# A change to a kernel

A Trainium2 kernel in raw Bass. Each change is traced through the code before it is run; then its result is given, and at the end why.

## The inputs

From the reference program:

~~~python
kernel_name = 'mk_gps_d4_gnn_r16_1f8160'
~~~

The reference program's inputs, by name, type and shape:

~~~text
x: float32 [3125, 256]
src: int32 [50000]
dst: int32 [50000]
edge_weight: float32 [50000]
L0_gnn_W: float32 [256, 256]
L0_gnn_att_src: float32 [4, 64]
L0_gnn_att_dst: float32 [4, 64]
L0_gnn_bias: float32 [256]
L0_gnn_gamma: float32 [256]
L0_gnn_beta: float32 [256]
L0_mix_w_qkv: float32 [256, 768]
L0_mix_b_qkv: float32 [768]
L0_mix_kln_g: float32 [32]
L0_mix_kln_b: float32 [32]
L0_mix_vln_g: float32 [32]
L0_mix_vln_b: float32 [32]
L0_mix_w1: float32 [256, 256]
L0_mix_b1: float32 [256]
L0_mix_w2: float32 [256, 256]
L0_mix_b2: float32 [256]
L0_ffn_gate_w: float32 [256, 8]
L0_ffn_gate_b: float32 [8]
L0_ffn_W1: float32 [8, 256, 512]
L0_ffn_b1: float32 [8, 512]
L0_ffn_W2: float32 [8, 512, 256]
L0_ffn_b2: float32 [8, 256]
L1_gnn_c1_w1: float32 [256, 256]
L1_gnn_c1_b1: float32 [256]
L1_gnn_c1_w2: float32 [256, 256]
L1_gnn_c1_b2: float32 [256]
L1_gnn_c1_g: float32 [256]
L1_gnn_c1_b: float32 [256]
L1_gnn_bn1_g: float32 [256]
L1_gnn_bn1_b: float32 [256]
L1_gnn_c2_w1: float32 [256, 256]
L1_gnn_c2_b1: float32 [256]
L1_gnn_c2_w2: float32 [256, 256]
L1_gnn_c2_b2: float32 [256]
L1_gnn_c2_g: float32 [256]
L1_gnn_c2_b: float32 [256]
L1_gnn_bn2_g: float32 [256]
L1_gnn_bn2_b: float32 [256]
L1_mix_W_qkv: float32 [256, 384]
L1_mix_W_out: float32 [128, 256]
L1_mix_b_out: float32 [256]
L1_ffn_Wg: float32 [256, 8]
L1_ffn_bg: float32 [8]
L1_ffn_bias: float32 [8]
L1_ffn_W1: float32 [8, 256, 512]
L1_ffn_b1: float32 [8, 512]
L1_ffn_W2: float32 [8, 512, 256]
L1_ffn_b2: float32 [8, 256]
L2_gnn_W: float32 [256, 256]
L2_gnn_att_src: float32 [8, 32]
L2_gnn_att_dst: float32 [8, 32]
L2_gnn_bias: float32 [256]
L2_gnn_gamma: float32 [256]
L2_gnn_beta: float32 [256]
L2_mix_W_qkv: float32 [256, 768]
L2_mix_b_qkv: float32 [768]
L2_mix_W_out: float32 [256, 256]
L2_mix_b_out: float32 [256]
L2_ffn_attention_mask: float32 [8, 1, 1, 256]
L2_ffn_wr: float32 [256, 1]
L2_ffn_br: float32 [1]
L2_ffn_w1: float32 [256, 1024]
L2_ffn_b1: float32 [1024]
L2_ffn_w2: float32 [1024, 256]
L2_ffn_b2: float32 [256]
L3_gnn_W1: float32 [256, 512]
L3_gnn_b1: float32 [512]
L3_gnn_W2: float32 [512, 512]
L3_gnn_b2: float32 [512]
L3_gnn_W3: float32 [512, 256]
L3_gnn_b3: float32 [256]
L3_mix_wq: float32 [256, 256]
L3_mix_wk: float32 [256, 256]
L3_mix_wv: float32 [256, 256]
L3_mix_wo: float32 [256, 256]
L3_mix_bo: float32 [256]
L3_mix_ln_k_g: float32 [64]
L3_mix_ln_k_b: float32 [64]
L3_mix_ln_v_g: float32 [64]
L3_mix_ln_v_b: float32 [64]
L3_ffn_Wr: float32 [256, 8]
L3_ffn_br: float32 [8]
L3_ffn_ln_g: float32 [8, 256]
L3_ffn_ln_b: float32 [8, 256]
L3_ffn_W1: float32 [8, 256, 1024]
L3_ffn_b1: float32 [8, 1024]
L3_ffn_W2: float32 [8, 1024, 256]
L3_ffn_b2: float32 [8, 256]
~~~

## The kernel

This version passes the check below. Parts that the changes do not touch are left out, as marked.

~~~python
import numpy as np
import concourse.bass as bass
from concourse import mybir
from contextlib import ExitStack
F32 = mybir.dt.float32
BF16 = mybir.dt.bfloat16
U16 = mybir.dt.uint16
I32 = mybir.dt.int32
ALU = mybir.AluOpType
ACT = mybir.ActivationFunctionType
AX = mybir.AxisListType.X
N, D, E = 3125, 256, 50000
P, T = 125, 25
# ... lines 14 to 26 left out
    def put(self, name, *key, by=1):
        v = self.value[name] = self.value.get(name, 0) + by
        assert v < 32000, name
        if key:
            self.steps[key] = (name, v)
        return self.sem(name), by
    def land(self, name, *key):
        return self.put(name, *key, by=16)
    def of(self, *key):
        name, v = self.steps.get(key, ("none", 1))
        return self.sem(name), v
# ... lines 38 to 41 left out
        self.aps, self.where = aps, {}
# ... lines 43 to 47 left out
    def take(self, *key, lo=0, hi=8):
        n = self.n[lo, hi] = self.n.get((lo, hi), 0) + 1
        i = lo + n % (hi - lo)
        before, self.held[i], self.where[key] = self.held[i], key, i
        return self.aps[i], before
    def of(self, *key):
        return self.aps[self.where.get(key, 0)]
# ... lines 55 to 62 left out
def bcast(v, n, k=1):
    s = list(v.shape)
    return v.unsqueeze(k).broadcast_to(s[:k] + [n] + s[k:])
def rows(v, n):
    return v.rearrange("(t p) f -> p t f", p=n)
def program(nc, inp, out):
    ctx = ExitStack()
    book = Book(lambda name: ctx.enter_context(nc.semaphore(name)))
    put, land, of, last = book.put, book.land, book.of, book.last
    arena = ctx.enter_context(nc.sbuf_tensor("arena", [128, WORDS], F32))
    banks = Banks([ctx.enter_context(nc.psum_tensor(f"bank{i}", [128, 512], F32)) for i in range(8)])
    def at(off, *dims, p=P, dt=F32):
        n = int(np.prod(dims))
        words = n if dt in (F32, I32) else (n + 1) // 2
        assert off + words <= WORDS, (off, words)
        v = arena[0:p, off:off + words]
        if dt != F32:
            v = v.bitcast(dt)
            v = v[:, 0:n]
        if len(dims) == 2:
            v = v.rearrange("p (a b) -> p a b", a=dims[0])
        elif len(dims) == 3:
            v = v.rearrange("p (a b c) -> p a b c", a=dims[0], b=dims[1])
        return v
    def dd(name, shape, dt=F32):
        return nc.dram_tensor(name, shape, dt, kind="Internal").ap()
# ... lines 89 to 102 left out
    X = at(X0, T, D)
    XN = at(XN0, T, D)
    XT = at(S0, 2, N, p=128)
    ident = at(K0, 128, p=128)
    ones = at(K0 + 128, 128, p=128)
# ... lines 108 to 110 left out
    tri = at(K0 + 520, 125)
# ... lines 112 to 328 left out
        for ps, before in pair:
# ... lines 330 to 559 left out
    def l3_mix_act(e):
# ... lines 561 to 580 left out
        for ci, (n0, w) in enumerate(CH):
# ... lines 582 to 587 left out
            for k in range(2):
# ... lines 589 to 591 left out
                e.activation(m3rc[ci % 2][:, k, 0:w], banks.of(g, "r", ci, k)[:, 0:w], ACT.Copy).then_inc(
# ... lines 593 to 601 left out
    def l3_mix_dve(e):
        g = "m3"
        def spread(u):
# ... lines 605 to 607 left out
            e.tensor_reduce(s2, tv, AX, ALU.add).then_inc(*put("heads_v", g, "summed", u))
# ... lines 609 to 648 left out
    def l1_mix_pe(e):
# ... lines 650 to 663 left out
        for t in range(T):
# ... lines 665 to 670 left out
            e.transpose(ps[0:P, 0:128], m1kT[:, t * P:(t + 1) * P], ident[:, :]).then_inc(*put("mix_p", g + "k", "mm", t))
        yield 220
        ps, before = banks.take(g, "ctx", **HIGH)
# ... lines 674 to 706 left out
    def l1_mix_act(e):
        g = "m1"
        for ci, (n0, w) in enumerate(CH):
            e.wait_ge(*of(g, "kmm", ci))
            e.activation(m1kT[:, n0:n0 + w], banks.of(g, "kT", ci)[:, 0:w], ACT.Copy).then_inc(
                *put("mix_s", g, "kT", ci))
        e.wait_ge(*of("c1a", "table"))
        for t in range(T):
            e.wait_ge(*of(g + "v", "mm", t))
            e.activation(m1vN[:, t, :], banks.of(g + "v", "out", t)[0:P, 0:128], ACT.Copy).then_inc(
                *put("mix_s", g + "v", "out", t))
            if t == 8:
                e.wait_ge(*of(g, "max"))
                e.activation(m1kT, m1kT, ACT.Exp, bias=m1sm[:, 0:1], accum_out=m1sm[:, 1:2]).then_inc(
                    *put("mix_s", g, "exp"))
        for t in range(T):
            e.wait_ge(*of(g + "k", "mm", t))
            e.activation(m1kN[:, t, :], banks.of(g + "k", "out", t)[0:P, 0:128], ACT.Copy).then_inc(
                *put("mix_s", g + "k", "out", t))
        for ci, (n0, w) in enumerate(CH):
# ... lines 727 to 730 left out
            e.activation(m1qc[i][:, 0:w], banks.of(g, "q", ci)[:, 0:w], ACT.Copy).then_inc(*put("mix_s", g, "q", ci))
# ... lines 732 to 734 left out
            e.activation(m1oc[i][:, 0:w], banks.of(g, "o", ci)[:, 0:w], ACT.Copy).then_inc(*put("mix_s", g, "o", ci))
    def l1_mix_dve(e):
        g = "m1"
        for ci, (n0, w) in enumerate(CH):
            yield 8 * ci + 4
            e.wait_ge(*of(g, "kT", ci))
            e.tensor_reduce(m1sm[:, 4 + ci:5 + ci], m1kT[:, n0:n0 + w], AX, ALU.max).then_inc(*put("mix_v"))
        yield 60
        e.wait_ge(*last("mix_v"))
        e.tensor_reduce(m1sm[:, 0:1], m1sm[:, 4:4 + len(CH)], AX, ALU.max, negate=True).then_inc(*put("mix_v", g, "max"))
# ... lines 745 to 784 left out
    def l2_mix_sp(e):
        e.dma_start(m2W, mat(inp["L2_mix_W_qkv"])).then_inc(*land("mix_w"))
        e.dma_start(m2b, inp["L2_mix_b_qkv"][0:512].partition_broadcast(P)).then_inc(*land("mix_w"))
        e.dma_start(m2bv, inp["L2_mix_b_qkv"][512:768].partition_broadcast(128)).then_inc(*land("mix_w"))
# ... lines 789 to 791 left out
    def l2_mix_pe(e):
        g, acc = "m2", {}
        def keys(b):
# ... lines 795 to 801 left out
            for j in range(5):
# ... lines 803 to 812 left out
                e.matmul(acc[2][0:1, 0:D], ones[0:P, 0:1], m2sq[t % 5], start=(t == 0), stop=(t == T - 1)).then_inc(
# ... lines 814 to 867 left out
    def l2_mix_act(e):
        g = "m2"
        def keys(b):
            ts = range(5 * b, 5 * b + 5)
            for t in ts:
# ... lines 873 to 876 left out
                e.activation(m2v[:, t % 10, 0:D], banks.of(g + "v", "out", t)[0:P, 0:D], ACT.Copy).then_inc(
# ... lines 878 to 897 left out
        def queries(ci):
# ... lines 899 to 909 left out
            for j in range(n):
                yield c_q(ci) + 28 + j
                e.wait_ge(*last("mix_s"))
                e.activation(m2junk, q[j], ACT.Square, accum_out=ss[:, j:j + 1]).then_inc(*put("mix_s", g, "qsum", ci))
# ... lines 914 to 916 left out
            for j in range(n):
                yield c_q(ci) + 39 + j
                e.wait_ge(*of(g, "qscale", ci))
                e.activation(q[j], q[j], ACT.Copy, scale=sc[:, j:j + 1]).then_inc(*put("mix_s", g, "qn", n0 // P + j))
            for kk in range(2):
# ... lines 922 to 925 left out
                e.activation(m2qT[ci % 2][:, kk, 0:w], banks.of(g, "turned", ci, kk)[:, 0:w], ACT.Copy).then_inc(
# ... lines 927 to 935 left out
    def l2_mix_dve(e):
        g = "m2"
        def begin():
            yield 0
            e.memset(m2v[:, :, D], 1.0).then_inc(*put("mix_v", g, "ones"))
# ... lines 941 to 1038 left out
    def settle(e, ins, sem, *key):
        ins.then_inc(*put(sem, *key))
        e.wait_ge(*last(sem))
# ... lines 1042 to 1090 left out
    def moe_sp(e, m):
        g = m.g
        def begin():
            for t0 in range(0, T, 5):
                e.dma_start(rows(SUM[0:N, :], P)[:, t0:t0 + 5, :], X[:, t0:t0 + 5, :]).then_inc(*land("moe_z", g, "empty"))
        if m.affine:
            begin()
        for t0 in range(0, T, 5):
# ... lines 1099 to 1101 left out
            e.dma_start(rows(XNT[0:N, :], P)[:, t0:t0 + 5, :], XN[:, t0:t0 + 5, :]).then_inc(*land("moe_t", g, "table"))
# ... lines 1103 to 1119 left out
        for i, t0 in enumerate(range(0, T, 5)):
# ... lines 1121 to 1124 left out
            else:
                e.dma_start(X[:, t0:t0 + 5, :], rows(SUM[0:N, :], P)[:, t0:t0 + 5, :]).then_inc(
# ... lines 1127 to 1129 left out
    def moe_pool(e, m):
# ... lines 1131 to 1141 left out
        e.wait_ge(*of(g, "rows"))
# ... lines 1143 to 1154 left out
    def moe_pe(e, m):
        g = m.g
        e.wait_ge(*of(g, "picked"))
        for key, lhs in (("R", upper), ("TO", ones[0:P, 0:P])):
# ... lines 1159 to 1163 left out
        ps, before = banks.take(g, "rows_")
# ... lines 1165 to 1244 left out
    def moe_dve(e, m):
# ... lines 1246 to 1248 left out
        ps = banks.of(g, "logits")[0:P, 0:200].rearrange("p (t e) -> p t e", e=8)
# ... lines 1250 to 1284 left out
        for i in range(1, 8):
            settle(e, e.tensor_tensor(m.st[:, i:i + 1], m.st[:, i - 1:i], m.tl[:, i - 1:i], ALU.add), "moe_v")
        for i in range(1, 8):
            settle(e, e.scalar_tensor_tensor(out=m.ei, in0=kj, scalar=m.st[:, i:i + 1], in1=m.ei, op0=ALU.is_ge,
# ... lines 1289 to 1291 left out
        settle(e, e.scalar_tensor_tensor(out=m.R, in0=bcast(m.st, T), scalar=float(SLOTS), in1=m.R, op0=ALU.mult,
                                         op1=ALU.add), "moe_v")
        for i, pick in enumerate((m.sel, m.o1)):
            for v, dst in ((m.R, m.sl), (m.cw, m.wi)):
                settle(e, e.tensor_tensor(m.TM, pick, v, ALU.mult), "moe_v")
                settle(e, e.tensor_reduce(dst[:, i, :], m.TM, AX, ALU.add), "moe_v")
        settle(e, e.tensor_scalar(m.shi, m.sl, 1.0 / 128, -127.0 / 256, ALU.mult, ALU.add), "moe_v")
        settle(e, e.tensor_scalar(m.shi, m.shi, MAGIC, None, ALU.add), "moe_v")
        settle(e, e.tensor_scalar(m.shi, m.shi, MAGIC, None, ALU.subtract), "moe_v")
        settle(e, e.scalar_tensor_tensor(out=m.slo, in0=m.shi, scalar=-128.0, in1=m.sl, op0=ALU.mult, op1=ALU.add), "moe_v")
        shi, slo, wi = (v.rearrange("p i t -> p (i t)") for v in (m.shi, m.slo, m.wi))
        e.wait_ge(*of(g, "table"))
        e.tensor_tensor(m.lo1, bcast(iota128[0:P, :], 2 * T), bcast(slo, 128, 2), ALU.is_equal).then_inc(*put("moe_v"))
        e.tensor_tensor(m.hi1, bcast(iota128[0:P, 0:64], 2 * T), bcast(shi, 64, 2), ALU.is_equal).then_inc(*put("moe_v"))
# ... lines 1306 to 1312 left out
        for i in range(2):
            e.wait_ge(*last("moe_v"))
            settle(e, e.tensor_tensor(m.wrest, m.wrest if i else m.wi, m.wb[i], ALU.subtract), "moe_v")
            e.tensor_copy(m.wb[i + 1], m.wrest).then_inc(*put("moe_v"))
        ps = banks.of(g, "rows_")
        e.wait_ge(*of(g, "partmm", 1))
        e.tensor_scalar(m.rno, ps[:, 0:64], 1.0, None, ALU.subtract).then_inc(*put("moe_v"))
        e.wait_ge(*last("moe_v"))
        settle(e, e.scalar_tensor_tensor(out=m.rid, in0=ps[:, 64:128], scalar=float(P), in1=m.rno, op0=ALU.mult, op1=ALU.add),
               "moe_v")
# ... lines 1323 to 1325 left out
        settle(e, e.tensor_scalar(m.rid[:, 0:NT], second, float(N), 128.0, ALU.is_ge, ALU.mult), "moe_v")
        settle(e, e.tensor_tensor(second, second, m.rid[:, 0:NT], ALU.add), "moe_v")
        settle(e, e.tensor_copy(m.ridi, m.rno), "moe_v", g, "rows")
# ... lines 1329 to 1383 left out
    def l2_ffn_sp(e):
# ... lines 1385 to 1387 left out
        e.dma_start(f2row, row_of(0, 0, N).partition_broadcast(P)).then_inc(*land("row", "f2", "row"))
    def l2_ffn_pe(e):
        g = "f2"
        e.wait_ge(*of(g, "loads"))
        ps, before = banks.take(g, "wT")
# ... lines 1393 to 1395 left out
        e.transpose(ps[0:T, 0:P], f2wN, ident[0:P, 0:P]).then_inc(*put("half_p", g, "wTmm"))
# ... lines 1397 to 1426 left out
    def l2_ffn_dve(e):
# ... lines 1428 to 1437 left out
        for ci, (n0, w) in enumerate(CH):
            t0, t1 = n0 // P, (n0 + w) // P
            for t in range(t0, t1):
                sc, lo, hi = f2wN[:, t:t + 1], t * P, (t + 1) * P
                e.wait_ge(*last("half_v"))
                if t:
                    e.tensor_scalar(f2jk[:, 0:lo], f2row[:, 0:lo], sc, None, ALU.is_ge, ALU.add,
                                    accum_out=f2r[:, 0, t:t + 1]).then_inc(*put("half_v"))
                e.wait_ge(*last("half_v"))
                e.tensor_scalar(f2jk[:, lo:N], f2row[:, lo:N], sc, None, ALU.is_gt, ALU.add,
                                accum_out=f2r[:, 1, t:t + 1]).then_inc(*put("half_v"))
                e.wait_ge(*last("half_v"))
                e.scalar_tensor_tensor(out=f2jk[:, lo:hi], in0=f2row[:, lo:hi], scalar=sc, in1=tri, op0=ALU.is_equal,
                                       op1=ALU.mult, accum_out=f2r[:, 2, t:t + 1]).then_inc(*put("half_v"))
# ... lines 1452 to 1463 left out
                                       op1=ALU.add).then_inc(*put("half_v", g, "x", "done", t))
    KC = 416
    NB, PB = 400, 40
    ROWS = KC // 4
    eidx, edl, ew = at(Q0, KC, p=128, dt=I32), at(Q0 + 416, KC, p=128), at(Q0 + 832, KC, p=128)
    etid, etidi = at(Q0 + 1248, KC, p=128), at(Q0 + 1664, KC, p=128, dt=I32)
    efirst = at(Q0 + 2080, KC, p=128)
    sRf, sRb = at(Q0 + 2496, 512, p=ROWS), at(Q0 + 3008, 512, p=ROWS)
    sB = [at(Q0 + 3520 + ROWS * i, ROWS, p=8) for i in range(4)]
    ncnt, nempty, ndinv = at(Q0 + 3936, T), at(Q0 + 3961, T), at(Q0 + 3986, T)
    J128 = at(Q0 + 4011, 128, p=128)
    eTK = at(Q0 + 4139, KC, p=T, dt=BF16)
    iotaL, iotaP = at(Q0 + 4347, P, p=128), at(Q0 + 4472, 1, p=128)
    J104 = J128[0:ROWS, 128 - ROWS:128]
    VAL = at(42000, NB, 6, p=128)
    ADR = at(44400, NB, p=128, dt=I32)
    p0 = XN0
    pSI, pDI = at(p0, NB, dt=I32), at(p0 + 400, NB, dt=I32)
    pT, pL, pW = at(p0 + 800, NB), at(p0 + 1200, NB), at(p0 + 1600, NB)
    pSLOT, pC1 = at(p0 + 2500, NB), at(p0 + 2900, NB)
    pSLOT_K = at(p0 + 2500, KC, p=128)
# ... lines 1485 to 1503 stand in the diff
        e.iota(iotaL.bitcast(I32), pattern=[[1, P]], base=0, channel_multiplier=0).then_inc(*put("prep_g"))
        e.iota(iotaP.bitcast(I32), pattern=[[1, 1]], base=0, channel_multiplier=1).then_inc(*put("prep_g"))
        e.iota(ADR, pattern=[[SPARE, NB]], base=128 * KC - P, channel_multiplier=1).then_inc(*put("prep_g"))
        e.iota(etidi, pattern=[[1, KC]], base=0, channel_multiplier=0).then_inc(*put("prep_g", "p", "iotas"))
        e.memset(J128, 0.0).then_inc(*put("prep_g"))
# ... lines 1509 to 1521 stand in the diff
                e.wait_ge(*of("p", "moved", b - 8))
            e.indirect_dma_start(out=REC[:, :], out_offset=bass.IndirectOffsetOnAxis(ap=ADR[:, b:b + 1], axis=0),
                                 in_=VAL[:, b, :], in_offset=None).then_inc(*land("sort%d" % (b % 8), "p", "moved", b))
        for i in range(8):
            e.wait_ge(*of("p", "moved", NB - 1 - i))
    def edges_sp(e):
        e.dma_start(pDI, inp["dst"].rearrange("(p b) -> p b", b=NB)).then_inc(*land("edges", "p", "targets"))
        e.dma_start(pSI, inp["src"].rearrange("(p b) -> p b", b=NB)).then_inc(*land("edges"))
        e.dma_start(pW, inp["edge_weight"].rearrange("(p b) -> p b", b=NB)).then_inc(
            *land("edges", "p", "edges"))
        e.dma_start(X, rows(inp["x"], P)).then_inc(*land("x", "x"))
    def prep_sp(e):
# ... lines 1534 to 1559 stand in the diff
                e.wait_ge(*of("p", "lifts"))
            for q in range(4):
# ... lines 1562 to 1578 stand in the diff
        for n in range(NB // 2):
            i, r = n // 20, n % 20
# ... lines 1581 to 1587 stand in the diff
                               start=True, stop=True)
            ins.then_inc(*put("prep_p", "p", "pairsmm", n))
    def prep_act(e):
        for i in range(3):
# ... lines 1592 to 1636 stand in the diff
        for c, src in ((5, pDI), (2, pW), (0, pSI)):
# ... lines 1638 to 1654 stand in the diff
                e.wait_ge(*of("p", "histmm", c - 2))
            elif c == 0:
# ... lines 1657 to 1664 stand in the diff
        settle(e, e.tensor_scalar(pNCH, banks.of("p", "tot")[:, 0:T], 1.0 / 128, 127.0 / 256, ALU.mult, ALU.add), "prep_v",
               "p", "tot")
        settle(e, e.tensor_scalar(pNCH, pNCH, MAGIC, None, ALU.add), "prep_v")
        settle(e, e.tensor_scalar(pNCH, pNCH, MAGIC, None, ALU.subtract), "prep_v")
        settle(e, e.tensor_tensor_scan(pCS, ones[:, 0:T], pNCH, 0.0, ALU.mult, ALU.add), "prep_v")
        e.wait_ge(*of("p", "upmm"))
        settle(e, e.tensor_copy(pUP[0:P, :], banks.of("p", "up")[0:P, 0:T]), "prep_v", "p", "up")
# ... lines 1672 to 1728 stand in the diff
        settle(e, e.tensor_scalar(etid, pSLOT_K, pCS[:, 0:1], None, ALU.is_ge), "prep_v")
        for t in range(1, T - 1):
            settle(e, e.scalar_tensor_tensor(out=etid, in0=pSLOT_K, scalar=pCS[:, t:t + 1], in1=etid, op0=ALU.is_ge,
                                             op1=ALU.add), "prep_v")
        settle(e, e.tensor_scalar(eTK, etid[0:T, :], iotaP[0:T, :], None, ALU.is_equal), "prep_v", "p", "tiles")
    r0 = XN0
    rREC = at(r0, KC, 6, p=128)
    rDST, rPREV, rNEXT = (at(r0 + 2496 + 512 * i, 512, p=ROWS) for i in range(3))
    rROW = [at(r0 + 4032 + 256 * i, 512, p=ROWS, dt=BF16) for i in range(3)]
    rNEb = at(r0 + 4800, KC, p=128)
    rB = [at(r0 + 5216 + 8 * i, 8, p=ROWS) for i in range(4)]
    rEDGE = at(r0 + 5256, 2, p=1)
    def order_sp(e):
        e.dma_start(rREC.rearrange("p k c -> p (k c)"), REC[0:128 * KC, :].rearrange("(p k) c -> p (k c)", p=128)).then_inc(
            *land("order", "o", "rec"))
        e.wait_ge(*of("o", "edge"))
        e.dma_start(DSTR[:, 0:1], rEDGE[:, 0:1]).then_inc(*land("order_e"))
        e.dma_start(DSTR[:, 512 * ROWS + 1:512 * ROWS + 2], rEDGE[:, 1:2]).then_inc(*land("order_e"))
        e.wait_ge(*of("o", "row", 3))
        e.dma_start(DSTR[:, 1:512 * ROWS + 1].rearrange("o (r j) -> (o r) j", j=512), rDST).then_inc(
            *land("order_e", "o", "dst"))
# ... lines 1750 to 1753 left out
        for i, dst in enumerate((SLR, STR, DLR)):
            e.wait_ge(*of("o", "row", i))
            e.dma_start(dst, rROW[i]).then_inc(*land("order_r", "o", "rows"))
        e.wait_ge(*of("o", "rows"))
        e.wait_ge(*of("o", "near"))
    def order_pe(e):
        e.wait_ge(*of("o", "rec"))
        v = rREC.rearrange("p (r g) c -> p g r c", g=4)
        for i, c in enumerate((3, 4, 1, 5)):
# ... lines 1763 to 1765 left out
            for g in range(4):
                ins = e.transpose(ps[0:ROWS, g * 128:(g + 1) * 128], v[:, g, :, c], ident[:, :])
            ins.then_inc(*put("order_p", "o", "rowmm", i))
        for i, (key, src) in enumerate((("first", rPREV), ("neb", rNEXT))):
            ps, before = banks.take("o", key)
            if before:
                e.wait_ge(*of(*before))
            e.wait_ge(*of("o", key + "row"))
            for g in range(4):
                ins = e.transpose(ps[:, g * ROWS:(g + 1) * ROWS], src[:, g * 128:(g + 1) * 128], ident[0:ROWS, 0:ROWS])
            ins.then_inc(*put("order_p", "o", key + "mm"))
        ps, before = banks.take("o", "rb")
# ... lines 1778 to 1785 left out
        ps, before = banks.take("o", "ends2")
        if before:
            e.wait_ge(*of(*before))
        for i in range(4):
            ins = e.matmul(ps[0:8, i * ROWS:(i + 1) * ROWS], rB[i], ident[0:ROWS, 0:ROWS] if i < 2 else J104, start=True,
                           stop=True)
        ins.then_inc(*put("order_p", "o", "endsmm"))
    def order_act(e):
        for i in range(3):
            e.wait_ge(*of("o", "rowmm", i))
            e.activation(rROW[i], banks.of("o", "row", i)[0:ROWS, :], ACT.Copy).then_inc(*put("order_s", "o", "row", i))
    def order_dve(e):
# ... lines 1798 to 1803 left out
        e.wait_ge(*of("o", "rowmm", 3))
# ... lines 1805 to 1811 left out
        for key, dst in (("first", efirst), ("neb", rNEb)):
            e.wait_ge(*of("o", key + "mm"))
            e.tensor_copy(dst.rearrange("p (r g) -> p g r", g=4), banks.of("o", key)[:, 0:KC].rearrange(
                "p (g r) -> p g r", g=4)).then_inc(*put("order_v", "o", key))
        e.wait_ge(*of("o", "rbmm"))
        settle(e, e.tensor_scalar(sRb, banks.of("o", "rb")[0:ROWS, :], -BIG, None, ALU.mult), "order_v", "o", "rb")
        for i, src in enumerate((sRf, sRb)):
            e.tensor_copy(rB[2 * i], src[:, 0:1].broadcast_to([ROWS, 8])).then_inc(*put("order_v"))
            settle(e, e.tensor_reduce(rB[2 * i + 1][:, 0:1], src, AX, ALU.min), "order_v")
            settle(e, e.tensor_copy(rB[2 * i + 1][:, 1:8], rB[2 * i + 1][:, 0:1].broadcast_to([ROWS, 7])), "order_v", "o",
# ... lines 1822 to 1830 left out
    class Pass:
        def __init__(self, g, table, width, acc, ring, weight=None, factor=None, extra=None):
            self.g, self.table, self.width, self.acc0 = g, table, width, acc
            self.weight, self.factor, self.extra = weight, factor, extra
            self.heads = 0 if factor is None else factor.shape[2]
# ... lines 1836 to 1843 left out
    def pass_pool(e, m, ready=None):
        if ready:
            e.wait_ge(*of(*ready))
        for k in range(KC):
            if k >= RING:
                e.wait_ge(*of(m.g, "summed", k - RING))
            e.indirect_dma_start(out=m.G[k % RING][:, 0:m.width], out_offset=None, in_=m.table[:, :],
                                 in_offset=bass.IndirectOffsetOnAxis(ap=eidx[:, k:k + 1], axis=0)).then_inc(
                *land("pass_g%d" % (k % RING), m.g, "rows", k))
    def pass_pe(e, m, steps=None, room=None):
        upto = beside(steps)
        for k in range(KC):
# ... lines 1856 to 1859 left out
            e.wait_ge(*of(m.g, "onehot", k))
# ... lines 1861 to 1863 left out
            else:
                e.wait_ge(*of(m.g, "rows", k))
# ... lines 1866 to 1868 left out
    def pass_act(e, m, steps=None):
        upto = beside(steps)
        for k in range(KC):
# ... lines 1872 to 1874 left out
            e.activation(m.G[k % RING][:, m.width:m.full], m.extra[:, k, :], ACT.Copy).then_inc(
                *put("pass_s", m.g, "extra", k))
        upto(9 * KC)
    def pass_dve(e, m, steps=None):
        upto = beside(steps)
        offs = []
        def onehot(k):
            if k < KC:
                if k >= SRING:
                    e.wait_ge(*of(m.g, "summed", k - SRING))
                if m.weight is None:
                    ins = e.tensor_scalar(m.S[k % SRING], iotaL, edl[:, k:k + 1], None, ALU.is_equal)
                else:
                    ins = e.tensor_scalar(m.S[k % SRING], iotaL, edl[:, k:k + 1], m.weight[:, k:k + 1], ALU.is_equal,
                                          ALU.mult)
                ins.then_inc(*put("pass_v", m.g, "onehot", k))
        def weigh(k):
            c = m.width // m.heads
            v = m.G[k % RING][:, 0:m.width].rearrange("p (h c) -> p h c", c=c)
            e.wait_ge(*of(m.g, "rows", k))
            e.tensor_tensor(v, v, bcast(m.factor[:, k, :], c, 2), ALU.mult).then_inc(*put("pass_v", m.g, "weighed", k))
        def add(k):
            if k % 16 == 0:
                offs[:] = [0] * 16 if e is count else nc.values_load_multi_w_load_instructions(
# ... lines 1899 to 1906 left out
        onehot(0)
        onehot(1)
        lag = 2 if m.heads else 1
        for k in range(KC + lag):
            upto(k)
            onehot(k + 2)
# ... lines 1913 to 1918 left out
    class Gat:
        def __init__(self, g, pre, H, C, eps, ng, w0):
            self.g, self.pre, self.H, self.C, self.eps, self.looks = g, pre, H, C, eps, KC // 16 - ng
            self.table, self.terms = dd("TAB" + g, [N, H * (C + 1)]), dd("TERM" + g, [N, H])
# ... lines 1923 to 1965 left out
    def source_loads_sp(e, a):
        e.dma_start(a.W[:, :, 0:D], mat(inp[a.pre + "_W"])).then_inc(*land("gat_w"))
        for v, name in zip(a.att, ("_att_src", "_att_dst")):
            e.dma_start(v, inp[a.pre + name].rearrange("a b -> (a b)").partition_broadcast(128)).then_inc(
                *land("gat_w", a.g, "loads"))
    def source_sp(e, a):
        e.wait_ge(*of(a.g, "ones"))
        for t0 in range(0, T, 5):
            e.wait_ge(*of(a.g, "out", t0 + 4))
            e.wait_ge(*of(a.g, "out", t0 + 3))
            e.dma_start(rows(a.table, P)[:, t0:t0 + 5, :], a.h1[:, t0:t0 + 5].rearrange("p t h c -> p t (h c)")).then_inc(
                *land("gat_t", a.g, "table"))
        e.wait_ge(*of(a.g, "term"))
        e.dma_start(rows(a.terms, P), a.asT).then_inc(*land("gat_u", a.g, "terms"))
# ... lines 1980 to 1982 left out
    def source_act(e, a):
        for t in range(1, T, 2):
            e.wait_ge(*of(a.g, "mm", t))
            ps = banks.of(a.g, "out", t)[0:P, :]
            e.activation(a.h1[:, t, :, 0:a.C], ps[:, 0:D].rearrange("p (h c) -> p h c", c=a.C), ACT.Copy).then_inc(
                *put("gat_s"))
            e.activation(a.asad[:, :, :, t], ps[:, D:D + 2 * a.H].rearrange("p (a h) -> p a h", a=2), ACT.Copy).then_inc(
# ... lines 1990 to 1996 left out
    def source_dve(e, a):
        e.memset(a.h1[:, :, :, a.C], 1.0).then_inc(*put("gat_v", a.g, "ones"))
# ... lines 1999 to 2008 left out
        settle(e, e.scalar_tensor_tensor(out=a.slN, in0=a.slN, scalar=0.2, in1=a.slN, op0=ALU.mult, op1=ALU.max), "gat_v")
# ... lines 2010 to 2017 left out
    def logits_sp(e, a):
        for n, i in enumerate(a.order):
# ... lines 2020 to 2025 left out
            for j, src in enumerate((SLR, DLR, STR)):
                if i >= a.looks and j != 1:
                    continue
                e.dma_start(a.pieces[n % 3][j], src.rearrange("r j -> (r j)")[i * 2048:(i + 1) * 2048].partition_broadcast(
                    (P, P, T)[j])).then_inc(*land("logit_p%d" % (n % 3), a.g, "piece", i))
# ... lines 2031 to 2082 left out
    def spread_act(e, a):
        H = a.H
        for n in range(6 * H):
            if n % 2:
                e.wait_ge(*of(a.g, "adxmm", n))
                e.activation(a.adx[:, n, :], banks.of(a.g, "adx", n)[0:P, 0:KC], ACT.Copy).then_inc(
                    *put("logit_s", a.g, "adx", n))
    def spread_dve(e, a):
# ... lines 2091 to 2097 left out
        for s in range(3):
            e.tensor_copy(a.as3[s], (a.hi, a.mid, a.lo)[s][0].rearrange("p h t -> p (h t)")).then_inc(*put("logit_v"))
# ... lines 2100 to 2110 left out
    def logits_dve(e, a):
        H, HT = a.H, a.H * T
        per = 512 // HT - (1 if H == 4 else 0)
        def hots(n):
            if n < KC // 16:
                i = a.order[n]
                e.wait_ge(*of(a.g, "piece", i))
# ... lines 2118 to 2143 left out
        settle(e, e.scalar_tensor_tensor(out=a.as_, in0=a.as_, scalar=0.2, in1=a.as_, op0=ALU.mult, op1=ALU.max), "logit_v")
        settle(e, e.tensor_tensor(a.ex, a.as_, a.ds_[:, :, H:2 * H], ALU.max), "logit_v", a.g, "logits")
    def largest_pe(e, a):
        H = a.H
        e.wait_ge(*of(a.g, "logits"))
        for h in range(H):
            v = a.ex[:, :, h].rearrange("p (r g) -> p g r", g=4)
            for i in range(2):
# ... lines 2152 to 2159 left out
                ins.then_inc(*put("big_p", a.g, "rowmm", i, h))
        for i in range(2):
# ... lines 2162 to 2165 left out
            e.matmul(ps[0:H, 0:ROWS], a.ends[i], J104 if i else ident[0:ROWS, 0:ROWS], start=True, stop=True).then_inc(
# ... lines 2167 to 2171 left out
            e.transpose(ps[0:ROWS, 0:H], a.endT[2 * i], ident[0:H, 0:H]).then_inc(*put("big_p", a.g, "inmm", i))
# ... lines 2173 to 2195 left out
    def largest_act(e, a):
        for h in range(a.H):
            e.wait_ge(*of(a.g, "rowmm", 1, h))
            e.activation(a.F[1][:, h, :], banks.of(a.g, "row", 1, h)[0:ROWS, :], ACT.Copy).then_inc(
                *put("big_s", a.g, "row", 1, h))
        for h in range(a.H):
            e.wait_ge(*of(a.g, "colmm", 1, h))
            e.activation(a.back[:, h, :], banks.of(a.g, "col", 1, h)[:, 0:KC], ACT.Copy).then_inc(
# ... lines 2204 to 2206 left out
    def largest_dve(e, a):
        H = a.H
        for h in range(H):
            e.wait_ge(*of(a.g, "rowmm", 0, h))
            e.tensor_copy(a.F[0][:, h, :], banks.of(a.g, "row", 0, h)[0:ROWS, :]).then_inc(*put("big_v", a.g, "row", 0, h))
        def scan(i):
            for h in range(H):
                ins = e.tensor_tensor_scan(a.F[i][:, h, :], (sRf, sRb)[i], a.F[i][:, h, :], -BIG, ALU.add, ALU.max)
            return ins
# ... lines 2216 to 2247 left out
        e.tensor_tensor(a.ex, a.as_, a.fm, ALU.subtract).then_inc(*put("big_v", a.g, "less"))
# ... lines 2249 to 2251 left out
    def rows_sp(e, a, free=None):
# ... lines 2253 to 2255 left out
        for t0 in range(0, T, 5):
            e.dma_start(a.h1[:, t0:t0 + 5].rearrange("p t h c -> p t (h c)"), rows(a.table, P)[:, t0:t0 + 5, :]).then_inc(
# ... lines 2258 to 2276 left out
        settle(e, e.scalar_tensor_tensor(out=den, in0=v[:, :, :, C], scalar=a.eps, in1=exs, op0=ALU.add, op1=ALU.add),
               "join_v")
# ... lines 2279 to 2320 left out
    def table_sp(e, g, table, src, done):
        for t0 in range(0, T, 5):
            for t in range(t0, t0 + 5):
                e.wait_ge(*of(*done(t)))
            e.dma_start(rows(table, P)[:, t0:t0 + 5, :], src[:, t0:t0 + 5, :]).then_inc(*land("table", g, "table"))
# ... lines 2326 to 2391 left out
    def conv_act(e, g, bb):
# ... lines 2393 to 2398 left out
        for ci, (n0, w) in enumerate(CH):
# ... lines 2400 to 2402 left out
            e.activation(c1ag[ci % 2][:, 1, 0:w], banks.of(g, "turned", ci, 1)[:, 0:w], ACT.Copy).then_inc(
# ... lines 2404 to 2530 left out
    def scaled_act(e, g, dst, f):
        for t in range(1, T, 2):
            e.wait_ge(*of(g, "mm", t))
            e.activation(dst[:, t, :], banks.of(g, "out", t)[0:P, 0:f], ACT.Copy, scale=ndinv[:, t:t + 1]).then_inc(
# ... lines 2535 to 2582 left out
    def l3_gnn_act(e):
        l3_mix_act(e)
        for ci, (n0, w) in enumerate(CH):
# ... lines 2586 to 2588 left out
            e.activation(d3ag[ci % 2][:, 1, 0:w], banks.of("d3a", "turned", ci, 1)[:, 0:w], ACT.Copy).then_inc(
# ... lines 2590 to 2882 left out
    count = Count()
    for step in (tensor_program, scalar_program, vector_program, gpsimd_program, sync_program):
# ... lines 2885 to 2921 left out
        elif name in _DERIVED:
# ... lines 2923 to 2934 left out
def kernel(**inputs):
# ... lines 2936 to 2939 left out
    aps = {n: nc.dram_tensor(n, a.shape, mybir.dt.from_np(a.dtype), kind="ExternalInput").ap()
# ... lines 2941 to 2945 left out
~~~

## The check

Each version is built for the chip and then run in the instruction-level simulator with its race detector on. The run must end, and the outputs must be finite and agree with the reference within bounds. A version can fail by a data race, a semaphore race, a deadlock, NaN or inf, wrong values, a read of memory that it has not written, or a refusal by the build. The simulator fills memory that was never written with NaN and refuses most reads of bytes that still belong to an earlier tile.

## Change 1, to the kernel above

~~~diff
--- before.py
+++ after.py
@@ -1485,19 +1485,23 @@
     pCS, pNCH, pTOT, pUP, pBASE = (at(p0 + 3600 + 32 * i, T, p=128) for i in range(5))
     pROW = [at(p0 + 4056 + 250 * i, 4, 125, p=100, dt=BF16) for i in range(3)]
     pCT, pNS = at(p0 + 2500, NB), at(p0 + 2900, NB)
-    pSEL = [at(p0 + 4600 + 1000 * i, 20, 2 * T) for i in range(2)]
+    pONES = at(p0 + 4806, 4, 125, p=100, dt=BF16)
+    pHC = [at(p0 + 5060 + 250 * i, 500, dt=BF16) for i in range(2)]
+    pIDB = at(p0 + 5560, P, dt=BF16)
+    pS0 = at(p0 + 5640, T, PB + 1, dt=BF16)
     pST = at(p0 + 6600, NB, T, dt=BF16)
     pX = [at(p0 + 11600 + 3500 * i, PB, 2 * T + P, p=128, dt=BF16) for i in range(2)]
-    pLR = at(p0 + 18600, PB, P, dt=BF16)
-    pHB = at(p0 + 21600, T, NB + 1)
+    pLR = [at(p0 + 18600 + 1250 * i, 20, P, dt=BF16) for i in range(2)]
+    pHB = [at(p0 + 21390 + 1025 * i, T, PB + 1) for i in range(NB // PB)]
     pSL = [at(p0 + 31640 + 1250 * i, 20, P, dt=BF16) for i in range(2)]
     pZ = [at(p0 + 31640 - 31640 * i, PB, P, p=128, dt=BF16) for i in range(2)]
     pPAD = at(p0 + 31640, KC, 6, p=128)
     pRANK = at(41300, NB)
     pJK = [at(41700 + 63 * i, P, dt=BF16) for i in range(4)]
+    pJS = [at(40600 + 25 * i, 2, T, dt=BF16) for i in range(4)]
     SPARE = 128 - P
     REC = dd("REC", [128 * KC + SPARE * NB, 6])
-    LROW, LIFT = dd("LROW", [NB, P], BF16), dd("LIFT", [3, NB, P], BF16)
+    LROW, LIFT = dd("LROW", [NB, P], BF16), dd("LIFT", [5, NB, P], BF16)
     SLR, STR, DLR = (dd(n, [ROWS, 512], BF16) for n in ("SLR", "STR", "DLR"))
     DSTR = dd("DSTR", [1, 512 * ROWS + 2])
     def prep_pool(e):
@@ -1509,13 +1513,13 @@
         e.wait_ge(*last("prep_g"))
         e.affine_select(out=J128, in_=J128, compare_op=ALU.not_equal, fill=1.0, base=-127, pattern=[[1, 128]],
                         channel_multiplier=1).then_inc(*put("prep_g", "p", "J"))
-        e.wait_ge(*of("p", "count"))
-        for z in pZ:
+        e.memset(pONES, 1.0).then_inc(*put("prep_g", "p", "one"))
+        for x in pX:
             e.wait_ge(*last("prep_g"))
-            e.memset(z[96:128], 1.0).then_inc(*put("prep_g", "p", "lifted"))
+            e.memset(x[96:128, :, 0:2 * T], 0.0).then_inc(*put("prep_g", "p", "blank"))
         for b in range(NB):
-            if b % PB == 0:
-                e.wait_ge(*of("p", "address", b // PB))
+            if b % 20 == 0:
+                e.wait_ge(*of("p", "address", b // 20))
                 if b == 0:
                     e.wait_ge(*of("p", "padded"))
             if b > 7:
@@ -1534,26 +1538,33 @@
         e.wait_ge(*of("p", "pad"))
         e.dma_start(REC[0:128 * KC, :].rearrange("(p k) c -> p (k c)", p=128), pPAD.rearrange("p k c -> p (k c)")).then_inc(
             *land("prep_pad", "p", "padded"))
-        for i, dsts in enumerate(((LROW,), (LIFT[1],), (LIFT[0], LIFT[2]))):
+        e.wait_ge(*of("p", "one"))
+        e.dma_start(LIFT[2].rearrange("(q r) c -> r q c", r=100), pONES).then_inc(*land("prep_rows", "p", "rows"))
+        for i, dsts in enumerate(((LROW,), (LIFT[1], LIFT[3]), (LIFT[0], LIFT[4]))):
             e.wait_ge(*of("p", "rowout", i))
             for dst in dsts:
                 e.dma_start(dst.rearrange("(q r) c -> r q c", r=100), pROW[i]).then_inc(*land("prep_rows", "p", "rows"))
         e.wait_ge(*of("p", "rows"))
-        e.wait_ge(*of("p", "lifted"))
-        for i in range(NB // PB):
-            if i:
-                e.wait_ge(*of("p", "onehot", i - 1))
-            if i > 1:
-                e.wait_ge(*of("p", "pairsmm", 20 * i - 21))
-            e.dma_start(pLR, LROW[i * PB:(i + 1) * PB, :].partition_broadcast(P)).then_inc(*land("prep_b"))
-            e.dma_start(pZ[i % 2][P:P + 2], LIFT[0:2, i * PB:(i + 1) * PB, :]).then_inc(*land("prep_b"))
-            e.dma_start(pX[i % 2][P + 1:P + 3, :, 2 * T:], LIFT[1:3, i * PB:(i + 1) * PB, :]).then_inc(
-                *land("prep_b", "p", "piece", i))
+        e.wait_ge(*of("p", "blank"))
+        for j in range(NB // 20):
+            i, r = j // 2, j % 2
+            if j > 1:
+                e.wait_ge(*of("p", "onehot", j - 2))
+            if r == 0:
+                bs = slice(i * PB, (i + 1) * PB)
+                if i == 0:
+                    e.wait_ge(*of("p", "histmm", NB // 20 - 1))
+                elif i > 1:
+                    e.wait_ge(*of("p", "pairsmm", 20 * i - 21))
+                e.dma_start(pZ[i % 2][P:P + 3], LIFT[0:3, bs, :]).then_inc(*land("prep_b"))
+                e.dma_start(pX[i % 2][P:P + 3, :, 2 * T:], LIFT[2:5, bs, :]).then_inc(*land("prep_b"))
+            e.dma_start(pLR[r], LROW[j * 20:(j + 1) * 20, :].partition_broadcast(P)).then_inc(
+                *land("prep_b", "p", "piece", j))
         e.wait_ge(*of("x"))
     def prep_pe(e):
         e.wait_ge(*of("p", "tl"))
         for i, src in enumerate((pL, pCT, pNS)):
-            ps, before = banks.take("p", "rowout", i)
+            ps, before = banks.take("p", "rowout", i, lo=0, hi=7)
             if before:
                 e.wait_ge(*of(*before))
             if i:
@@ -1562,17 +1573,27 @@
                 ins = e.transpose(ps[0:100, q * 125:(q + 1) * 125], src[:, q * 100:(q + 1) * 100], ident[0:P, 0:P])
             ins.then_inc(*put("prep_p", "p", "rowmm", i))
         e.wait_ge(*of("p", "st"))
+        all_, before = banks.take("p", "count", lo=7, hi=8)
+        if before:
+            e.wait_ge(*of(*before))
+        def count(c):
+            e.wait_ge(*of("p", "small", c))
+            e.matmul(all_[0:P, 0:500], pIDB, pHC[c % 2], start=(c == 0), stop=(c == NB // 20 - 1)).then_inc(
+                *put("prep_p", "p", "countmm", c))
         for c in range(NB // 20):
-            ps, before = banks.take("p", "hist", c)
+            ps, before = banks.take("p", "hist", c, lo=0, hi=7)
             if before:
                 e.wait_ge(*of(*before))
             e.wait_ge(*of("p", "sl", c))
             for j in range(20):
                 ins = e.matmul(ps[0:P, j * T:(j + 1) * T], pSL[c % 2][:, j, :], pST[:, c * 20 + j, :], start=True, stop=True)
             ins.then_inc(*put("prep_p", "p", "histmm", c))
+            if c:
+                count(c - 1)
+        count(NB // 20 - 1)
         e.wait_ge(*of("p", "count"))
         for key, lhs in (("tot", ones[0:P, :]), ("up", upper)):
-            ps, before = banks.take("p", key)
+            ps, before = banks.take("p", key, lo=0, hi=7)
             if before:
                 e.wait_ge(*of(*before))
             e.matmul(ps[0:lhs.shape[1], 0:T], lhs, ncnt, start=True, stop=True).then_inc(*put("prep_p", "p", key + "mm"))
@@ -1581,7 +1602,7 @@
             if r == 0:
                 e.wait_ge(*of("p", "lo", i))
             if n > 7:
-                e.wait_ge(*of("p", "picked", n - 8))
+                e.wait_ge(*of("p", "pairs", n - 8))
             for j in range(2):
                 b = 2 * r + j
                 ins = e.matmul(banks.aps[n % 8][0:P, 175 * j:175 * j + 175], pZ[i % 2][:, b, :], pX[i % 2][:, b, :],
@@ -1592,45 +1613,34 @@
             e.wait_ge(*of("p", "rowmm", i))
             e.activation(pROW[i].rearrange("p q c -> p (q c)"), banks.of("p", "rowout", i)[0:100, 0:500], ACT.Copy).then_inc(
                 *put("prep_s", "p", "rowout", i))
+        e.activation(pIDB, ident[0:P, 0:P], ACT.Copy).then_inc(*put("prep_s"))
         for c in range(NB // 20):
             e.wait_ge(*of("p", "histmm", c))
-            if c == 0:
-                e.wait_ge(*of("p", "hb"))
-            e.activation(pHB[:, :, 1 + c * 20:21 + c * 20], banks.of("p", "hist", c)[0:P, 0:500].rearrange(
-                "p (j t) -> p t j", t=T), ACT.Copy).then_inc(*put("prep_s", "p", "hist", c))
+            if c > 1:
+                e.wait_ge(*of("p", "countmm", c - 2))
+            h = banks.of("p", "hist", c)[0:P, 0:500]
+            e.activation(pHC[c % 2], h, ACT.Copy).then_inc(*put("prep_s", "p", "small", c))
+            e.activation(pHB[c // 2][:, :, 1 + c % 2 * 20:21 + c % 2 * 20], h.rearrange("p (j t) -> p t j", t=T), ACT.Copy).then_inc(
+                *put("prep_s", "p", "hist", c))
         e.wait_ge(*of("p", "deg"))
         e.activation(ndinv, ndinv, ACT.Sqrt).then_inc(*put("prep_s", "p", "root"))
-        def high(i):
-            if i < NB // PB:
-                if i > 1:
-                    e.wait_ge(*of("p", "pairsmm", 20 * i - 21))
-                e.activation(pX[i % 2][0:P, :, 0:T], pHB[:, :, i * PB:(i + 1) * PB].rearrange("p t b -> p b t"), ACT.Copy
-                             ).then_inc(*put("prep_s", "p", "hi", i))
-        e.wait_ge(*of("p", "bases"))
-        high(0)
-        for n in range(NB // 2):
-            i, r = n // 20, n % 20
-            if r == 2:
-                high(i + 1)
-            e.wait_ge(*of("p", "pairs", n))
-            if n > 19 and r % 10 == 0:
-                e.wait_ge(*of("p", "chosen", n // 10 - 2))
-            e.activation(pSEL[n // 10 % 2][:, 2 * (n % 10):2 * (n % 10) + 2, :],
-                         banks.aps[n % 8][0:P, 0:350].rearrange("p (j c) -> p j c", c=175)[:, :, 0:2 * T], ACT.Copy
-                         ).then_inc(*put("prep_s", "p", "picked", n))
+        for i in range(NB // PB):
+            e.wait_ge(*of("p", "scan", i))
+            if i > 1:
+                e.wait_ge(*of("p", "pairsmm", 20 * i - 21))
+            e.activation(pX[i % 2][0:P, :, 0:T], pHB[i][:, :, 0:PB].rearrange("p t b -> p b t"), ACT.Copy
+                         ).then_inc(*put("prep_s", "p", "hi", i))
     def prep_dve(e):
         for v in (iotaL, iotaP):
             e.wait_ge(*of("p", "iotas"))
             settle(e, e.tensor_copy(v, v.bitcast(I32)), "prep_v")
         e.tensor_copy(etid, etidi).then_inc(*put("prep_v"))
-        e.memset(pHB[:, :, 0], 0.0).then_inc(*put("prep_v", "p", "hb"))
         e.memset(pPAD, 0.0).then_inc(*put("prep_v"))
         e.memset(VAL, 0.0).then_inc(*put("prep_v"))
         e.memset(pRANK, 0.0).then_inc(*put("prep_v"))
-        for x in pX:
-            e.memset(x[96:128, :, 0:2 * T], 0.0).then_inc(*put("prep_v"))
-            e.memset(x[96:128, :, 2 * T:], 1.0).then_inc(*put("prep_v"))
+        e.memset(pS0, 1.0).then_inc(*put("prep_v"))
         e.wait_ge(*last("prep_v"))
+        e.memset(pS0[:, :, 0], 0.0).then_inc(*put("prep_v"))
         e.memset(pPAD[:, :, 1], -1.0).then_inc(*put("prep_v"))
         e.memset(pPAD[:, :, 5], -1.0).then_inc(*put("prep_v", "p", "pad"))
         e.wait_ge(*of("p", "edges"))
@@ -1638,17 +1648,16 @@
             ins = e.tensor_copy(VAL[0:P, :, c], src)
             ins.then_inc(*put("prep_v"))
         e.wait_ge(*last("prep_v"))
-        for val, t, l in ((VAL[0:P, :, 5], pT, pL), (VAL[0:P, :, 0], VAL[0:P, :, 4], VAL[0:P, :, 3])):
+        def split(val, t, l, key):
             settle(e, e.tensor_scalar(t, val, 0.008, -0.496, ALU.mult, ALU.add), "prep_v")
             settle(e, e.tensor_scalar(t, t, MAGIC, None, ALU.add), "prep_v")
             settle(e, e.tensor_scalar(t, t, MAGIC, None, ALU.subtract), "prep_v")
             settle(e, e.scalar_tensor_tensor(out=l, in0=t, scalar=-125.0, in1=val, op0=ALU.mult, op1=ALU.add), "prep_v",
-                   "p", "tl" if t is pT else "sltl")
-            if t is pT:
-                settle(e, e.tensor_scalar(pCT, pT, -12.0, None, ALU.add), "prep_v")
-                settle(e, e.scalar_tensor_tensor(out=pNS, in0=pCT, scalar=-0.5, in1=pCT, op0=ALU.mult, op1=ALU.mult),
-                       "prep_v", "p", "lifts")
-        e.tensor_copy(VAL[0:P, :, 1], pL).then_inc(*put("prep_v"))
+                   "p", key)
+        split(VAL[0:P, :, 5], pT, pL, "tl")
+        settle(e, e.tensor_scalar(pCT, pT, -12.0, None, ALU.add), "prep_v")
+        settle(e, e.scalar_tensor_tensor(out=pNS, in0=pCT, scalar=-0.5, in1=pCT, op0=ALU.mult, op1=ALU.mult),
+               "prep_v", "p", "lifts")
         e.tensor_tensor(pST, bcast(iotaL[0:P, 0:T], NB), bcast(pT, T, 2), ALU.is_equal).then_inc(*put("prep_v", "p", "st"))
         for c in range(NB // 20):
             if c > 1:
@@ -1657,8 +1666,36 @@
                 e.wait_ge(*of("p", "padded"))
             e.tensor_tensor(pSL[c % 2], bcast(iotaL[0:P, :], 20), bcast(pL[:, c * 20:(c + 1) * 20], P, 2),
                             ALU.is_equal).then_inc(*put("prep_v", "p", "sl", c))
+        split(VAL[0:P, :, 0], VAL[0:P, :, 4], VAL[0:P, :, 3], "sltl")
+        e.tensor_copy(VAL[0:P, :, 1], pL).then_inc(*put("prep_v"))
+        e.wait_ge(*of("p", "rowmm", 2))
+        e.memset(pSLOT, 0.0).then_inc(*put("prep_v"))
+        def onehot(j):
+            i, r = j // 2, j % 2
+            if i < NB // PB:
+                e.wait_ge(*of("p", "piece", j))
+                if i > 1:
+                    e.wait_ge(*of("p", "pairsmm", 20 * i - 21))
+                bs = slice(20 * r, 20 * r + 20)
+                e.tensor_scalar(pX[i % 2][0:P, bs, 2 * T:], pLR[r], iotaP[0:P, :], None, ALU.is_equal).then_inc(*put("prep_v"))
+                e.tensor_scalar(pZ[i % 2][0:P, bs, :], pLR[r], iotaP[0:P, :], None, ALU.is_equal).then_inc(
+                    *put("prep_v", "p", "onehot", j))
+        def scan(i):
+            if i < NB // PB:
+                v = pHB[i].rearrange("p t b -> p (t b)")
+                settle(e, e.tensor_copy(pHB[i][:, :, 0], pHB[i - 1][:, :, PB] if i else pBASE[0:P, :]), "prep_v")
+                settle(e, e.tensor_tensor_scan(v, pS0.rearrange("p t b -> p (t b)"), v, 0.0, ALU.mult, ALU.add), "prep_v",
+                       "p", "scan", i)
+        def low(i):
+            if i < NB // PB:
+                x = pX[i % 2]
+                e.wait_ge(*of("p", "hi", i))
+                e.tensor_tensor(x[0:P, :, T:2 * T], pHB[i][:, :, 0:PB].rearrange("p t b -> p b t"),
+                                x[0:P, :, 0:T], ALU.subtract).then_inc(*put("prep_v", "p", "lo", i))
         e.wait_ge(*of("p", "hist", NB // 20 - 1))
-        settle(e, e.tensor_reduce(ncnt, pHB[:, :, 1:NB + 1], AX, ALU.add), "prep_v", "p", "count")
+        e.wait_ge(*of("p", "countmm", NB // 20 - 1))
+        settle(e, e.tensor_reduce(ncnt, banks.of("p", "count")[0:P, 0:500].rearrange("p (j t) -> p t j", t=T), AX, ALU.add),
+               "prep_v", "p", "count")
         e.tensor_scalar(nempty, ncnt, 0.0, None, ALU.is_equal).then_inc(*put("prep_v"))
         e.tensor_scalar(ndinv, ncnt, 1.0, None, ALU.add).then_inc(*put("prep_v", "p", "deg"))
         e.wait_ge(*of("p", "totmm"))
@@ -1672,57 +1709,40 @@
         settle(e, e.tensor_tensor(pTOT, pCS, pNCH, ALU.subtract), "prep_v")
         settle(e, e.scalar_tensor_tensor(out=pBASE[0:P, :], in0=pTOT[0:P, :], scalar=128.0, in1=pUP[0:P, :], op0=ALU.mult,
                                          op1=ALU.add), "prep_v")
-        for t in range(T):
-            ins = e.tensor_tensor_scan(pHB[:, t, 0:NB], ones[0:P, 0:1].broadcast_to([P, NB]), pHB[:, t, 0:NB],
-                                       pBASE[0:P, t:t + 1], ALU.mult, ALU.add)
-        settle(e, ins, "prep_v", "p", "bases")
-        def onehots(i, step):
-            if i < NB // PB:
-                x = pX[i % 2]
-                if step == 0:
-                    e.wait_ge(*of("p", "piece", i))
-                    if i > 1:
-                        e.wait_ge(*of("p", "pairsmm", 20 * i - 21))
-                    e.tensor_scalar(x[0:P, :, 2 * T:], pLR, iotaP[0:P, :], None, ALU.is_equal).then_inc(*put("prep_v"))
-                elif step == 1:
-                    e.tensor_scalar(pZ[i % 2][0:P], pLR, iotaP[0:P, :], None, ALU.is_equal).then_inc(
-                        *put("prep_v", "p", "onehot", i))
-                else:
-                    e.wait_ge(*of("p", "hi", i))
-                    e.tensor_tensor(x[0:P, :, T:2 * T], pHB[:, :, i * PB:(i + 1) * PB].rearrange("p t b -> p b t"),
-                                    x[0:P, :, 0:T], ALU.subtract).then_inc(*put("prep_v", "p", "lo", i))
-        for step in range(3):
-            onehots(0, step)
+        scan(0)
+        onehot(0)
+        onehot(1)
+        low(0)
         for n in range(NB // 2):
             i, r = n // 20, n % 20
-            if r in (4, 7, 12):
-                onehots(i + 1, (4, 7, 12).index(r))
+            if r == 0:
+                scan(i + 1)
+            elif r in (4, 8):
+                onehot(2 * i + 1 + r // 4)
+            elif r == 12:
+                low(i + 1)
             e.wait_ge(*of("p", "pairsmm", n))
             if n > 1:
                 e.wait_ge(*of("p", "pairs", n - 2))
             for j in range(2):
-                ins = e.scalar_tensor_tensor(out=pJK[2 * (n % 2) + j], in0=banks.aps[n % 8][0:P, 175 * j + 50:175 * j + 175],
-                                             scalar=1.0, in1=tri, op0=ALU.is_ge, op1=ALU.mult,
-                                             accum_out=pRANK[:, 2 * n + j:2 * n + j + 1])
+                b, ps, o = 2 * n + j, banks.aps[n % 8][0:P, :], 175 * j
+                e.scalar_tensor_tensor(out=pJK[2 * (n % 2) + j], in0=ps[:, o + 50:o + 175], scalar=1.0, in1=tri,
+                                       op0=ALU.is_ge, op1=ALU.mult, accum_out=pRANK[:, b:b + 1])
+                ins = e.scalar_tensor_tensor(out=pJS[2 * (n % 2) + j], in0=ps[:, o:o + 50].rearrange("p (s t) -> p s t", t=T),
+                                             scalar=1.0, in1=bcast(pST[:, b, :], 2), op0=ALU.mult, op1=ALU.mult,
+                                             accum_out=pSLOT[:, b:b + 1])
             ins.then_inc(*put("prep_v", "p", "pairs", n))
             if r % 10 == 9:
-                c = n // 10
-                sel = pSEL[c % 2].rearrange("p b (s t) -> p b s t", t=T)
-                e.wait_ge(*of("p", "picked", n))
-                settle(e, e.tensor_tensor(sel, sel, bcast(pST[:, c * 20:(c + 1) * 20, :], 2, 2), ALU.mult), "prep_v")
-                settle(e, e.tensor_reduce(pSLOT[:, c * 20:(c + 1) * 20], pSEL[c % 2], AX, ALU.add), "prep_v",
-                       "p", "chosen", c)
-            if r == 19:
-                bs = slice(i * PB, (i + 1) * PB)
+                bs = slice(n // 10 * 20, n // 10 * 20 + 20)
                 s, c1 = pSLOT[:, bs], pC1[:, bs]
                 e.wait_ge(*last("prep_v"))
-                settle(e, e.tensor_tensor(s, s, pRANK[:, bs], ALU.add), "prep_v", "p", "rank", i)
+                settle(e, e.tensor_tensor(s, s, pRANK[:, bs], ALU.add), "prep_v")
                 settle(e, e.tensor_scalar(c1, s, 1.0 / 128, -127.0 / 256, ALU.mult, ALU.add), "prep_v")
                 settle(e, e.tensor_scalar(c1, c1, MAGIC, None, ALU.add), "prep_v")
                 settle(e, e.tensor_scalar(c1, c1, MAGIC, None, ALU.subtract), "prep_v")
                 settle(e, e.scalar_tensor_tensor(out=s, in0=c1, scalar=-128.0, in1=s, op0=ALU.mult, op1=ALU.add), "prep_v")
                 settle(e, e.scalar_tensor_tensor(out=s, in0=s, scalar=float(KC), in1=c1, op0=ALU.mult, op1=ALU.add), "prep_v")
-                settle(e, e.tensor_copy(ADR[0:P, bs], s), "prep_v", "p", "address", i)
+                settle(e, e.tensor_copy(ADR[0:P, bs], s), "prep_v", "p", "address", n // 10)
         e.wait_ge(*of("p", "root"))
         e.reciprocal(ndinv, ndinv).then_inc(*put("prep_v"))
         settle(e, e.tensor_copy(pSLOT_K, etid), "prep_v")
~~~

### Trace

1. The hunks in order.
 - Allocations: `pONES`, `pHC`, `pIDB`, `pS0` and `pJS` are new. `pLR` becomes two halves, `pHB` becomes ten pieces, and `LIFT` gets 5 rows.
 - Pool: the `count` wait and the `pZ` memsets go. Memsets of `pONES` and of `pX[...][96:128, :, 0:2T]` (key `blank`) come in, and addresses are waited per 20 columns.
 - SP: the ones row is stored, and pieces are loaded in 20 half-steps on `prep_b`.
 - PE: takes are limited to banks 0 to 6, bank 7 accumulates counts, and pair matmuls wait on `pairs`.
 - ACT: `pIDB` and `pHC` are written, `high` waits on `scan`, and `pSEL` is gone.
 - DVE: the pX memsets go. `split`, `onehot`, `scan`, `low` and a fused slot selection come in.

2. Space, in words from p0: pROW ends at 4806, pONES 5056, pHC 5560, pIDB 5623, pS0 5640+513=6153, pST 11600, pX 18600, pLR 21100. pHB runs from 21390 to 31640, where pSL, pPAD and `pZ[0]` begin. `pJS` runs 40600 to 40700, below pRANK at 41300. The new buffers do not overlap one another. `pZ[1]` lies over pSI, pDI, pT, pL and pW, as before.

3. Could the first `pZ[0][125:128]` DMA overwrite pPAD before its store has read it? SP waits `histmm` 19 for i=0. That matmul waits `sl`, and `sl` 0 waits `padded`. The store is complete, so this closes.

4. Bank 7: `take("p", "count", lo=7, hi=8)` gives 7 + n%1 = 7, and hist takes 0 to 6. Counts run over c=0 to 19 with `start=(c == 0)` and no other group in that bank. `countmm` 19 precedes the DVE reduce. `tot` and `up` follow `count`, and the pairs follow `lo`, which is later still. pHC slot c%2 waits `countmm` c-2. PE issues hist c, then count c-1, so no cycle forms. Counts up to 125 are exact in bf16.

5. Arithmetic. pS0 is 0 in column 0 and 1 elsewhere, so the flattened scan restarts at each t. Column 0 holds `pBASE`, or the previous piece's column 40. The scan reads columns 0 to 40, all written: ACT writes 1 to 40 and the copy writes 0. The lift is NS·1 + CT·CT + 1·NS = -(difference)²/2, plus the one-hot match, with values exact in bf16. Rows 125 to 127 of the first 50 columns are zero. Finite and correct, provided the orders hold.

6. pSLOT aliases pCT. The memset waits `rowmm` 2, after which PE has read pCT and pNS. `pZ[1]` one-hots cover pL only after that wait and after DVE's own use of pL. The slot sums are read after `last("prep_v")`. These close.

7. Half-step loads on SP, by hand. At j=0, r=0, `histmm` 19 is waited, then the pZ, pX and `pLR[0]` DMAs are issued with 16 each on `prep_b`. `piece` 0 is recorded as 48. At j=1 the test `if j > 1` is false and `r == 0` is false, so `pLR[1]` is issued at once, also on `prep_b`; `piece` 1 is 64. Four DMAs may then be in flight on one semaphore while DVE's `onehot(0)` waits for 48.

8. Can the fourth DMA's increments help to reach 48? The Trainium skill's DMA page says each participating engine posts its own +1 and completion is not FIFO per issuing engine. It warns that two DMAs in flight sharing a semaphore let a wait pass before the earlier one has landed. For example, 40 from the first three plus 8 from `pLR[1]` meet 48 with `pLR[0]` or a lift row incomplete. Nothing between j=0 and j=1 prevents it.

9. A middle trip. At j=2, SP waits `onehot` 0 only, then issues pZ, pX and `pLR[0]`, bringing the total to 112. `pLR[1]` from j=1 may still be in flight while DVE waits 64 for `piece` 1. The same holds at the later odd half-steps: the wait on `onehot` j-2 leaves piece j-1 outstanding, to the last, j=19. In the removed code, the next piece was issued only after `onehot` i-1, and that followed the whole previous piece, so no later increments were outstanding at a wait. The defect is new.

10. The moved memset: Pool writes `x[96:128, :, 0:2 * T]` and posts `blank`. Its only waiter is SP, before the pieces. ACT's hi 0 writes `pX[0][0:P, :, 0:T]`, overlapping partitions 96 to 124. It waits `scan` 0. DVE issues `scan(0)` before `onehot(0)`, whose `piece` 0 wait is the first DVE event that follows `blank`. Earlier DVE waits on other engines here are `iotas`, `edges`, `padded`, `rowmm` 2, hist and counts, `totmm` and `upmm`, and none is posted after the memset. So that write has no order against Pool's memset, though the memset normally runs much earlier. From hi 1 on, `scan(1)` follows the `piece` 0 wait and the order holds.

11. Pair steps: PE n waits `pairs` n-8, whose increment sits on the second of DVE's last reads. `pJK` and `pJS` slots wait `pairs` n-2. Pool at b=20k waits `address` k, which DVE posts after each ten pairs. No deadlock appears. The scalar-tensor operands are PSUM with SBUF, one PSUM tensor each, which is legal.

12. Ranking. Two ordering faults remain. The shared `prep_b` count is ambiguous from the first half-step on, since j=1 is issued unconditionally and its increments begin before or around the `piece` 0 wait. The hi 0 overlap with the Pool memset is a missing order that comes into play only once `scan` 0 is posted, at about the moment the ambiguous wait is reached. The loads were issued well before that, so the forecast is a semaphore race on `prep_b`, with a data race on `pX[0]` as the nearest alternative.

Verdict before the run: it fails with a semaphore race (chance of passing: 7 in 100).

### Result

The version failed with a data race.

~~~text
RaceCondition: Single-core race (core 0)
WRITE(arena) without proper synchronization with prior op WRITE(arena) which is Pool instruction #38, but this WRITE is only synchronized with Pool instructions through #34.
Prior Instruction I-79228 :  PL Memset wait:S[prep_g]>=7 out=[dt.bfloat16@arena_set+9866400:[[102400, 32], [175, 40], [1, 50]]] mode=Const constant=0  update:S[prep_g]++1
Current Instruction I-26569 : ACT Activation wait:S[prep_v]>=58 out=[dt.bfloat16@arena_set+36000:[[102400, 125], [175, 40], [1, 25]]] in=[dt.float32@arena_set+27790:[[51200, 125], [1, 40], [41, 25]], 0, 1, 0] func=ActivationFunctionType.Copy  update:S[prep_s]++1
~~~

## Trying a fix

Step 10 found this fault: Pool #38, the `blank` memset of `pX[0]`, is unordered with ACT's hi 0, which knows Pool only through #34; `prep_v` 58 does not carry `blank`. ACT needs that wait. The shared `prep_b` count of steps 7 to 9 is mended too.

~~~diff
--- before.py
+++ after.py
@@ -1557,8 +1557,8 @@
                 elif i > 1:
                     e.wait_ge(*of("p", "pairsmm", 20 * i - 21))
-                e.dma_start(pZ[i % 2][P:P + 3], LIFT[0:3, bs, :]).then_inc(*land("prep_b"))
-                e.dma_start(pX[i % 2][P:P + 3, :, 2 * T:], LIFT[2:5, bs, :]).then_inc(*land("prep_b"))
+                e.dma_start(pZ[i % 2][P:P + 3], LIFT[0:3, bs, :]).then_inc(*land("prep_b0"))
+                e.dma_start(pX[i % 2][P:P + 3, :, 2 * T:], LIFT[2:5, bs, :]).then_inc(*land("prep_b0"))
             e.dma_start(pLR[r], LROW[j * 20:(j + 1) * 20, :].partition_broadcast(P)).then_inc(
-                *land("prep_b", "p", "piece", j))
+                *land("prep_b%d" % r, "p", "piece", j))
         e.wait_ge(*of("x"))
     def prep_pe(e):
@@ -1625,4 +1625,5 @@
         e.wait_ge(*of("p", "deg"))
         e.activation(ndinv, ndinv, ACT.Sqrt).then_inc(*put("prep_s", "p", "root"))
+        e.wait_ge(*of("p", "blank"))
         for i in range(NB // PB):
             e.wait_ge(*of("p", "scan", i))
~~~

The `blank` wait puts both Pool memsets before every hi copy, and in `prep_pool` Pool needs nothing from ACT to reach them, so no cycle forms there. With one semaphore per half, piece j+2 is issued only after `onehot` j, hence after the wait for piece j; no uncounted increment can help. One more semaphore is taken in all. The remaining risk is a race in the pair steps or a later stage that this early stop hid. Chance of passing: 82 in 100.

The patched version passed the check.

The run confirms that the message is gone; the patched version was not run on a chip. What Pool runs before `prep_pool` is left out above, so for those lines the absence of a cycle rests on the passing run. The `blank` wait cures the reported fault and keeps the memsets on Pool. It also makes hi 0 wait for the memset of `pX[1]`, slightly more than it needs. `prep_b0` and `prep_b1` keep both half-step loads in flight. No run tested that hunk alone, so its need is argued from the code, not proven.

## Why change 1 failed

The deciding rule, from the Trainium skill's architecture page, is that engines order one another only through semaphores. The replaced code had DVE do these memsets, and DVE's own `prep_v` counts, ending in `bases`, covered them before `high(0)`.

The missing order is real on a chip: a late memset would zero high parts of the bases. Whether a run would be harmed is unclear (not run).

The trace in hindsight. Step 12 went wrong. It put step 10's pair, which the run reported, below the `prep_b` count, on the ground that "the loads were issued well before that". When loads are issued decides nothing: the ambiguous count matters at DVE's wait. That wait is in `onehot(0)`, after `scan(0)`, and the post of `scan` 0 releases ACT's write. The uncovered write is therefore reachable before the ambiguous wait is passed, and no wait orders it on any schedule.

Steps 7 to 9 hold on recount: 48, 64, then 112, with `pLR[1]` free to help meet 48. Its increments are ordered neither after the wait nor after the increments that the wait counted. No run shows whether the checker would have named this here.

To carry over. When an initialising memset moves to another engine, check that every other read or write of those bytes is ordered before or after it by waits or explicit drains, directly or through a chain of them; the old engine's counts by themselves no longer cover it. When two missing orders are found, rank them by which unordered access the waits release first.
